# L0 edge pipeline: merged PSUM evacuations on the Activation engine, and the rstd scaling of gathered rows split between the Vector and Activation engines

A Trainium2 kernel in raw Bass, reviewed for correctness before it was run.

## The reference

~~~python
import numpy as np
import jax
import jax.numpy as jnp
def _softmax(x, axis=-1):
    return jax.nn.softmax(x, axis=axis)
def _gelu(x):
    return jax.nn.gelu(x, approximate=True)
def _silu(x):
    return jax.nn.silu(x)
def _sigmoid(x):
    return jax.nn.sigmoid(x)
def _layernorm(x, axis=-1, eps=1e-05):
    m = jnp.mean(x, axis=axis, keepdims=True)
    v = jnp.var(x, axis=axis, keepdims=True)
    return (x - m) / jnp.sqrt(v + eps)
def _scatter_add(tgt, idx, src, axis=0):
    return tgt.at[idx].add(src)
def _segment_sum(src, seg, n):
    return jax.ops.segment_sum(src, seg, n)
kernel_name = 'mk_gnn_resnorm_d4_gnn_r32_29bca6'
def setup_inputs(seed: int=0):
    np.random.seed(seed)
    _w = jnp.asarray
    def _rec_inputs():
        import jax
        import jax.numpy as jnp
        _gk = jax.random.key(seed)
        x = -0.0003713 + 1 * jax.random.normal(jax.random.fold_in(_gk, 1), (3125, 128), jnp.float32)
        src = jax.random.randint(jax.random.fold_in(_gk, 2), (100000,), 0, 3125, jnp.int32)
        dst = jnp.minimum((3125 * jax.random.uniform(jax.random.fold_in(_gk, 3), (100000,)) ** 2.0).astype(jnp.int32), 99999)
        _o = jnp.argsort(dst, stable=True)
        src = src[_o]
        dst = dst[_o]
        edge_attr_32 = 0.000189758 + 1.00013 * jax.random.normal(jax.random.fold_in(_gk, 12), (100000, 32), jnp.float32)
        edge_attr_64 = -5.3897e-05 + 0.999841 * jax.random.normal(jax.random.fold_in(_gk, 13), (100000, 64), jnp.float32)
        edge_weight = -0.000414295 + 0.999828 * jax.random.normal(jax.random.fold_in(_gk, 15), (100000,), jnp.float32)
        return (x, src, dst, edge_attr_32, edge_attr_64, edge_weight)
    x, src, dst, edge_attr_32, edge_attr_64, edge_weight = _rec_inputs()
    def _L0_gnn_setup():
        import jax, jax.numpy as jnp
        import numpy as np
        N = 3125
        E = 12500
        ND = 128
        ED = 64
        HD = 128
        EPS = 1e-05
        def _layernorm(x, g, b):
            m = x.mean(-1, keepdims=True)
            v = ((x - m) ** 2).mean(-1, keepdims=True)
            return (x - m) / jnp.sqrt(v + EPS) * g + b
        key = jax.random.key(seed)
        ks = jax.random.split(key, 16)
        def lin(k, fi, fo):
            s = 1.0 / np.sqrt(fi)
            kw, kb = jax.random.split(k)
            return (jax.random.uniform(kw, (fi, fo), jnp.float32, -s, s), jax.random.uniform(kb, (fo,), jnp.float32, -s, s))
        msg_w1, msg_b1 = lin(ks[3], 2 * ND + ED, HD)
        msg_w2, msg_b2 = lin(ks[4], HD, HD)
        upd_w1, upd_b1 = lin(ks[5], ND + HD, HD)
        upd_w2, upd_b2 = lin(ks[6], HD, ND)
        return {'node_feats': jax.random.normal(ks[0], (N, ND), jnp.float32), 'edge_feats': jax.random.normal(ks[1], (E, ED), jnp.float32), 'edge_index': jax.random.randint(ks[2], (2, E), 0, N, dtype=jnp.int32), 'msg_w1': msg_w1, 'msg_b1': msg_b1, 'ln1_g': jnp.ones((HD,), jnp.float32), 'ln1_b': jnp.zeros((HD,), jnp.float32), 'msg_w2': msg_w2, 'msg_b2': msg_b2, 'upd_w1': upd_w1, 'upd_b1': upd_b1, 'ln2_g': jnp.ones((HD,), jnp.float32), 'ln2_b': jnp.zeros((HD,), jnp.float32), 'upd_w2': upd_w2, 'upd_b2': upd_b2}
    _L0_gnn_all = _L0_gnn_setup()
    _L0_gnn_in = {k: v for k, v in _L0_gnn_all.items() if k in ('msg_w1', 'msg_b1', 'ln1_g', 'ln1_b', 'msg_w2', 'msg_b2', 'upd_w1', 'upd_b1', 'ln2_g', 'ln2_b', 'upd_w2', 'upd_b2')}
    del _L0_gnn_all
    def _L1_gnn_setup():
        import jax, jax.numpy as jnp
        import numpy as np
        N_NODES = 3125
        N_EDGES = 50000
        D_FEAT = 128
        key = jax.random.key(seed)
        k1, k2, k3, k4 = jax.random.split(key, 4)
        feat = jax.random.normal(k1, (N_NODES, D_FEAT), dtype=jnp.float32)
        edge_weight = jax.random.normal(k2, (N_EDGES,), dtype=jnp.float32)
        beta = jnp.ones((1,), dtype=jnp.float32)
        eps = jnp.zeros((1,), dtype=jnp.float32)
        src = jax.random.randint(k3, (N_EDGES,), 0, N_NODES, dtype=jnp.int64)
        dst = jax.random.randint(k4, (N_EDGES,), 0, N_NODES, dtype=jnp.int64)
        return {'feat': feat, 'edge_weight': edge_weight, 'beta': beta, 'eps': eps, 'src': src, 'dst': dst}
    _L1_gnn_all = _L1_gnn_setup()
    _L1_gnn_in = {k: v for k, v in _L1_gnn_all.items() if k in ('beta', 'eps')}
    del _L1_gnn_all
    def _L2_gnn_setup():
        import jax, jax.numpy as jnp
        import numpy as np
        N_NODES = 3125
        N_EDGES = 50000
        IN_DIM = 128
        OUT_DIM = 128
        EDGE_DIM = 32
        EPS = 1e-05
        def _layernorm(h, gamma, beta):
            mu = jnp.mean(h, axis=-1, keepdims=True)
            var = jnp.var(h, axis=-1, keepdims=True)
            return (h - mu) * jax.lax.rsqrt(var + EPS) * gamma + beta
        key = jax.random.key(seed)
        ks = jax.random.split(key, 10)
        hid = OUT_DIM * 2
        x = jax.random.normal(ks[0], (N_NODES, IN_DIM), dtype=jnp.float32)
        edge_index = jax.random.randint(ks[1], (2, N_EDGES), 0, N_NODES, dtype=jnp.int64)
        edge_attr = jax.random.normal(ks[2], (N_EDGES, EDGE_DIM), dtype=jnp.float32)
        W1 = jax.random.normal(ks[3], (IN_DIM + EDGE_DIM, hid), dtype=jnp.float32) / np.sqrt(IN_DIM + EDGE_DIM)
        b1 = jnp.zeros((hid,), jnp.float32)
        g1 = jnp.ones((hid,), jnp.float32)
        be1 = jnp.zeros((hid,), jnp.float32)
        W2 = jax.random.normal(ks[4], (hid, OUT_DIM), dtype=jnp.float32) / np.sqrt(hid)
        b2 = jnp.zeros((OUT_DIM,), jnp.float32)
        Wu = jax.random.normal(ks[5], (IN_DIM + OUT_DIM, OUT_DIM), dtype=jnp.float32) / np.sqrt(IN_DIM + OUT_DIM)
        bu = jnp.zeros((OUT_DIM,), jnp.float32)
        gu = jnp.ones((OUT_DIM,), jnp.float32)
        beu = jnp.zeros((OUT_DIM,), jnp.float32)
        return {'x': x, 'edge_index': edge_index, 'edge_attr': edge_attr, 'W1': W1, 'b1': b1, 'g1': g1, 'be1': be1, 'W2': W2, 'b2': b2, 'Wu': Wu, 'bu': bu, 'gu': gu, 'beu': beu}
    _L2_gnn_all = _L2_gnn_setup()
    _L2_gnn_in = {k: v for k, v in _L2_gnn_all.items() if k in ('W1', 'b1', 'g1', 'be1', 'W2', 'b2', 'Wu', 'bu', 'gu', 'beu')}
    del _L2_gnn_all
    def _L3_gnn_setup():
        import jax, jax.numpy as jnp
        import numpy as np
        N_NODES = 10000
        N_EDGES = 20000
        IN_CH = 128
        OUT_CH = 128
        key = jax.random.key(seed)
        k1, k2, k3, k4 = jax.random.split(key, 4)
        x = jax.random.normal(k1, (N_NODES, IN_CH), dtype=jnp.float32)
        edge_index = jax.random.randint(k2, (2, N_EDGES), 0, N_NODES, dtype=jnp.int64)
        bound = 1.0 / np.sqrt(2 * IN_CH)
        W = jax.random.uniform(k3, (OUT_CH, 2 * IN_CH), dtype=jnp.float32, minval=-bound, maxval=bound)
        b = jax.random.uniform(k4, (OUT_CH,), dtype=jnp.float32, minval=-bound, maxval=bound)
        return {'x': x, 'W': W, 'b': b, 'edge_index': edge_index}
    _L3_gnn_all = _L3_gnn_setup()
    _L3_gnn_in = {k: v for k, v in _L3_gnn_all.items() if k in ('W', 'b')}
    del _L3_gnn_all
    return {'x': x, 'src': src, 'dst': dst, 'edge_attr_32': edge_attr_32, 'edge_attr_64': edge_attr_64, 'edge_weight': edge_weight, 'L0_gnn_msg_w1': _L0_gnn_in['msg_w1'], 'L0_gnn_msg_b1': _L0_gnn_in['msg_b1'], 'L0_gnn_ln1_g': _L0_gnn_in['ln1_g'], 'L0_gnn_ln1_b': _L0_gnn_in['ln1_b'], 'L0_gnn_msg_w2': _L0_gnn_in['msg_w2'], 'L0_gnn_msg_b2': _L0_gnn_in['msg_b2'], 'L0_gnn_upd_w1': _L0_gnn_in['upd_w1'], 'L0_gnn_upd_b1': _L0_gnn_in['upd_b1'], 'L0_gnn_ln2_g': _L0_gnn_in['ln2_g'], 'L0_gnn_ln2_b': _L0_gnn_in['ln2_b'], 'L0_gnn_upd_w2': _L0_gnn_in['upd_w2'], 'L0_gnn_upd_b2': _L0_gnn_in['upd_b2'], 'L1_gnn_beta': _L1_gnn_in['beta'], 'L1_gnn_eps': _L1_gnn_in['eps'], 'L2_gnn_W1': _L2_gnn_in['W1'], 'L2_gnn_b1': _L2_gnn_in['b1'], 'L2_gnn_g1': _L2_gnn_in['g1'], 'L2_gnn_be1': _L2_gnn_in['be1'], 'L2_gnn_W2': _L2_gnn_in['W2'], 'L2_gnn_b2': _L2_gnn_in['b2'], 'L2_gnn_Wu': _L2_gnn_in['Wu'], 'L2_gnn_bu': _L2_gnn_in['bu'], 'L2_gnn_gu': _L2_gnn_in['gu'], 'L2_gnn_beu': _L2_gnn_in['beu'], 'L3_gnn_W': _L3_gnn_in['W'], 'L3_gnn_b': _L3_gnn_in['b']}
def reference(x, src, dst, edge_attr_32, edge_attr_64, edge_weight, L0_gnn_msg_w1, L0_gnn_msg_b1, L0_gnn_ln1_g, L0_gnn_ln1_b, L0_gnn_msg_w2, L0_gnn_msg_b2, L0_gnn_upd_w1, L0_gnn_upd_b1, L0_gnn_ln2_g, L0_gnn_ln2_b, L0_gnn_upd_w2, L0_gnn_upd_b2, L1_gnn_beta, L1_gnn_eps, L2_gnn_W1, L2_gnn_b1, L2_gnn_g1, L2_gnn_be1, L2_gnn_W2, L2_gnn_b2, L2_gnn_Wu, L2_gnn_bu, L2_gnn_gu, L2_gnn_beu, L3_gnn_W, L3_gnn_b):
    import jax
    import jax.numpy as jnp
    def _L0_gnn_ref(node_feats, edge_feats, edge_index, msg_w1, msg_b1, ln1_g, ln1_b, msg_w2, msg_b2, upd_w1, upd_b1, ln2_g, ln2_b, upd_w2, upd_b2):
        import jax, jax.numpy as jnp
        import numpy as np
        N = 3125
        E = 12500
        ND = 128
        ED = 64
        HD = 128
        EPS = 1e-05
        def _layernorm(x, g, b):
            m = x.mean(-1, keepdims=True)
            v = ((x - m) ** 2).mean(-1, keepdims=True)
            return (x - m) / jnp.sqrt(v + EPS) * g + b
        src, tgt = (edge_index[0], edge_index[1])
        src_bi = jnp.concatenate([src, tgt], 0)
        tgt_bi = jnp.concatenate([tgt, src], 0)
        ef_bi = jnp.concatenate([edge_feats, edge_feats], 0)
        mi = jnp.concatenate([node_feats[src_bi], node_feats[tgt_bi], ef_bi], 1)
        h = jax.nn.relu(_layernorm(mi @ msg_w1 + msg_b1, ln1_g, ln1_b)) @ msg_w2 + msg_b2
        agg = jax.ops.segment_sum(h, tgt_bi, num_segments=node_feats.shape[0])
        ui = jnp.concatenate([node_feats, agg], 1)
        upd = jax.nn.relu(_layernorm(ui @ upd_w1 + upd_b1, ln2_g, ln2_b)) @ upd_w2 + upd_b2
        return node_feats + upd
    def _L1_gnn_ref(feat, edge_weight, beta, eps, src, dst):
        import jax, jax.numpy as jnp
        import numpy as np
        N_NODES = 3125
        N_EDGES = 50000
        D_FEAT = 128
        n = feat.shape[0]
        norm = jnp.sqrt(jnp.sum(feat * feat, axis=-1, keepdims=True))
        norm_h = feat / jnp.maximum(norm, 1e-12)
        e = beta[0] * edge_weight
        seg_max = jax.ops.segment_max(e, src, num_segments=n)
        p = jnp.exp(e - seg_max[src])
        seg_sum = jax.ops.segment_sum(p, src, num_segments=n)
        p = p / seg_sum[src]
        msg = norm_h[src] * p[:, None]
        agg = jax.ops.segment_sum(msg, dst, num_segments=n)
        return (1.0 + eps[0]) * feat + agg
    def _L2_gnn_ref(x, edge_index, edge_attr, W1, b1, g1, be1, W2, b2, Wu, bu, gu, beu):
        import jax, jax.numpy as jnp
        import numpy as np
        N_NODES = 3125
        N_EDGES = 50000
        IN_DIM = 128
        OUT_DIM = 128
        EDGE_DIM = 32
        EPS = 1e-05
        def _layernorm(h, gamma, beta):
            mu = jnp.mean(h, axis=-1, keepdims=True)
            var = jnp.var(h, axis=-1, keepdims=True)
            return (h - mu) * jax.lax.rsqrt(var + EPS) * gamma + beta
        row, col = (edge_index[0], edge_index[1])
        msg_in = jnp.concatenate([x[row], edge_attr], axis=-1)
        h = msg_in @ W1 + b1
        h = jax.nn.gelu(_layernorm(h, g1, be1), approximate=False)
        msg = h @ W2 + b2
        agg = jax.ops.segment_sum(msg, col, num_segments=x.shape[0])
        u = jnp.concatenate([x, agg], axis=-1) @ Wu + bu
        u = jax.nn.gelu(_layernorm(u, gu, beu), approximate=False)
        return u + x
    def _L3_gnn_ref(x, W, b, edge_index):
        import jax, jax.numpy as jnp
        import numpy as np
        N_NODES = 10000
        N_EDGES = 20000
        IN_CH = 128
        OUT_CH = 128
        src, dst = (edge_index[0], edge_index[1])
        x_i = x[dst]
        x_j = x[src]
        feat = jnp.concatenate([x_i, x_j - x_i], axis=-1)
        msg = feat @ W.T + b
        out = jax.ops.segment_max(msg, dst, num_segments=x.shape[0])
        return jnp.where(jnp.isfinite(out), out, 0.0)
    edge_index = jnp.stack([src, dst])
    x = _layernorm(x + _L0_gnn_ref(x, edge_attr_64, edge_index, L0_gnn_msg_w1, L0_gnn_msg_b1, L0_gnn_ln1_g, L0_gnn_ln1_b, L0_gnn_msg_w2, L0_gnn_msg_b2, L0_gnn_upd_w1, L0_gnn_upd_b1, L0_gnn_ln2_g, L0_gnn_ln2_b, L0_gnn_upd_w2, L0_gnn_upd_b2), axis=-1)
    x = _layernorm(x + _L1_gnn_ref(x, edge_weight, L1_gnn_beta, L1_gnn_eps, src, dst), axis=-1)
    x = _layernorm(x + _L2_gnn_ref(x, edge_index, edge_attr_32, L2_gnn_W1, L2_gnn_b1, L2_gnn_g1, L2_gnn_be1, L2_gnn_W2, L2_gnn_b2, L2_gnn_Wu, L2_gnn_bu, L2_gnn_gu, L2_gnn_beu), axis=-1)
    x = _layernorm(x + _L3_gnn_ref(x, L3_gnn_W, L3_gnn_b, edge_index), axis=-1)
    return x
_drawn_inputs = setup_inputs
def setup_inputs(seed=0):
    import zlib
    import numpy as np
    out = dict(_drawn_inputs(seed))
    spreads = {'L0_gnn_ln1_g': (1.0, 0.2),
     'L0_gnn_ln1_b': (0.0, 0.411),
     'L0_gnn_ln2_g': (1.0, 0.2),
     'L0_gnn_ln2_b': (0.0, 0.363),
     'L2_gnn_b1': (0.0, 0.1),
     'L2_gnn_g1': (1.0, 0.2),
     'L2_gnn_be1': (0.0, 0.1),
     'L2_gnn_b2': (0.0, 0.1),
     'L2_gnn_bu': (0.0, 0.8),
     'L2_gnn_gu': (1.0, 0.2),
     'L2_gnn_beu': (0.0, 0.1)}
    factors = {'edge_attr_64': 3.768,
     'edge_weight': 6.197,
     'L0_gnn_msg_b1': 4.205,
     'L0_gnn_upd_b1': 55.77}
    for name, (base, spread) in spreads.items():
        noise = np.random.default_rng([zlib.crc32(name.encode()), seed]).standard_normal(out[name].shape)
        drawn = base * np.exp(spread * noise) if base else spread * noise
        out[name] = jnp.asarray(drawn.astype(out[name].dtype))
    for name, factor in factors.items():
        out[name] = (out[name] * factor).astype(out[name].dtype)
    return out
~~~

## The kernel before

This version passed the check below.

Parts that the change does not touch are left out, as marked.

~~~python
import concourse.bass as bass
from concourse import mybir
from contextlib import ExitStack
P = 128
N = 3125
NBLK = 25
NPAD = NBLK * P
DUMMY = NPAD - 1
E = 100000
NCH = 784
EP = NCH * P
CB = 4
NBAT = NCH // CB
NG = NBAT // 2
GE = 2 * CB * P
TR = NPAD + P
KT = 4
XW = 132
BIG = 3.0e38
MASK = 2.0 ** 120
MAGIC = float(0x5f3759df)
EPS = 1e-5
# ... lines 23 to 25 left out
ALU = mybir.AluOpType
ACT = mybir.ActivationFunctionType
AX = mybir.AxisListType.X
class Queues:
# ... lines 30 to 36 left out
    def sem(self, name):
        s = self.ctx.enter_context(self.nc.semaphore(name))
# ... lines 39 to 110 left out
def build(nc, A, out):
    with ExitStack() as ctx:
        Q = Queues(nc, ctx)
        op, dma = Q.op, Q.dma
        def sb(name, shape, dt=F32):
            return ctx.enter_context(nc.sbuf_tensor(name, [P] + shape, dt))
        def dram(name, shape, dt=F32):
            return nc.dram_tensor(name, shape, dt).ap()
        AW = 40400
        arena = Arena(sb("arena", [AW]), AW)
        PS = ctx.enter_context(nc.psum_tensor("PS", [P, 4096], F32))
        def bank(i, n=512):
            return PS[:, 512 * i:512 * i + n]
        ident = sb("ident", [P])
# ... lines 125 to 210 left out
        def bc(v, n=NBLK):
            return v.unsqueeze(1).to_broadcast([P, n, v.shape[1]])
        def bf(v, f=P):
            return v.unsqueeze(2).to_broadcast([P, v.shape[1], f])
        def flat(v):
            return v.rearrange("p a b -> p (a b)")
        PN = PS[:, 0:NPAD].rearrange("p (b f) -> p b f", f=P)
# ... lines 218 to 222 left out
        def transposed(src, dst):
# ... lines 224 to 228 left out
            step("act", lambda e: e.activation(dst, PN, ACT.Copy))
        def table(xT, w, width, T, big, bias=None):
            for b0 in range(0, NBLK, 13):
                nb_ = min(13, NBLK - b0)
# ... lines 233 to 244 left out
            load([lambda e: e.dma_start(T.rearrange("(b p) d -> p b d", p=P), big)])
        def rsqrt_steps(v, rs, h, a):
            def guess(e):
                e.tensor_scalar(h, v, -0.5, None, ALU.mult)
# ... lines 249 to 256 left out
            return steps
        def rsqrt(v, rs, h, a, *after):
            toks = list(after)
            for fn in rsqrt_steps(v, rs, h, a):
                toks = [op("dve", fn, *toks)]
            return toks[0]
        HALF = ((0, 12), (12, NBLK))
# ... lines 264 to 273 left out
        def turn(src):
# ... lines 275 to 280 left out
            return go
        def out_of_psum(dst, func=ACT.Copy, **kw):
            return on("act", lambda e, s: e.activation(dst[:, s, :], PN[:, s, :], func, **kw))
        def times(pairs):
# ... lines 285 to 346 left out
        def gather(sems, b, T, idx, dst, *after):
# ... lines 348 to 352 left out
            return tok
        def pipeline(stages):
            last = max(lag for lag, _ in stages)
            for i in range(NBAT + last):
# ... lines 357 to 371 left out
        def grow(v, g):
            return row(v[g * GE:(g + 1) * GE], GE)
        def backend(b, nh, psT, psB, s, Ob, H, rowsR, after_T, op0, op1, init, srcs=None):
            g, h0 = b // 2, (b % 2) * CB * P
            kr = rowsR[g % len(rowsR)][:, h0:h0 + CB * P]
# ... lines 377 to 381 left out
            put("scan", b, op("dve", scan, after_T, g0("kR", g), g0("scan", b - 1), g0("B", b - 2)))
        def backend2(b, nh, psB, s, Ob, H):
            def B(e):
                for c in range(CB):
# ... lines 386 to 402 left out
        def sort_by_destination(dI, dFt, sFt, wI, dPf):
            L = Queues(nc, ctx, "f_")
# ... lines 405 to 409 left out
            KW = EP // 8
# ... lines 411 to 444 left out
            J = 14
            FW = 99
            R = [arena.get(J, FW) for _ in range(2)]
            O = [arena.get(J * P) for _ in range(2)]
# ... lines 449 to 497 left out
        def edge_lists():
# ... lines 499 to 509 left out
            load([
# ... lines 511 to 519 left out
                lambda e: e.dma_start(cols[:, 0:1], A["L0_gnn_ln1_g"].rearrange("(n a) -> n a", a=1)),
                lambda e: e.dma_start(cols[:, 1:2], A["L0_gnn_ln1_b"].rearrange("(n a) -> n a", a=1)),
                lambda e: e.dma_start(beta[:, :], row(A["L1_gnn_beta"], 1)),
                lambda e: e.dma_start(epsc[:, :], row(A["L1_gnn_eps"], 1)),
# ... lines 524 to 530 left out
            step("dve", lambda e: e.tensor_reduce(small[:, 0, 0:1], kt, AX, ALU.add))
            step("pe", lambda e: e.matmul(PS[:, 0:1], onesF[:, :], small[:, 0, 0:1], start=True, stop=True))
            step("dve", lambda e: e.tensor_copy(flag[:, 1:2], PS[:, 0:1]))
            mark = arena.at
            sort_by_destination(dI, dFt, sFt, wI, dPf)
# ... lines 536 to 564 left out
            def tr_lists(e):
                for i in range(3):
                    for t in range(7):
                        o = 1024 * i + 112 * t + (64 if t >= 4 else 0)
                        ins = e.transpose(PS[:, o:o + 112], rows[0:112, i, t, :], ident[0:112, 0:112])
                return ins
            step("pe", tr_lists)
            def ev_lists(e):
                for i, d in enumerate((srcF, dstF, eF)):
                    e.tensor_copy(d[:, 0:448], PS[:, 1024 * i:1024 * i + 448])
                    ins = e.tensor_copy(d[:, 448:784], PS[:, 1024 * i + 512:1024 * i + 848])
                    if i == 0:
                        e.tensor_copy(srcI[:, 0:448], PS[:, 0:448])
                        e.tensor_copy(srcI[:, 448:784], PS[:, 512:848])
                return ins
            step("dve", ev_lists)
            def first_dst(e):
                e.matmul(PS[:, 3072:3584], onesF[0:1, :], dstF[0:1, 0:512], start=True, stop=True)
                return e.matmul(PS[:, 3584:3856], onesF[0:1, :], dstF[0:1, 512:784], start=True, stop=True)
            step("pe", first_dst)
            step("dve", lambda e: e.tensor_copy(sampB, PS[:, 3072:3856]))
            lists = state["last"]
            L0_tables()
# ... lines 588 to 611 left out
            def windows(e):
# ... lines 613 to 615 left out
                e.tensor_copy(d0I[:, :], d0B)
                return e.tensor_tensor(rel, dstF[:, :].rearrange("p (g c) -> p g c", c=8), bf(d0B, 8), ALU.subtract)
            step("dve", windows)
            step("dve", lambda e: e.tensor_scalar(out_w, rel, float(P), None, ALU.is_ge))
# ... lines 620 to 625 left out
            step("dve", lambda e: e.tensor_scalar(idxG[:, :], rel.rearrange("p g c -> p (g c)"), float(DUMMY), None,
                                                  ALU.add))
            step("pe", lambda e: e.matmul(PS[:, 4000:4001], onesF[:, :], small[:, 13, 0:1], start=True, stop=True))
            step("dve", lambda e: e.tensor_copy(flag[:, 0:1], PS[:, 4000:4001]))
            Q.wait("dve", [gathered])
            def within(e):
                for b in range(NBLK):
                    ins = e.tensor_scalar(sub[:, b, :], sub[:, b, :], nodeid[:, b:b + 1], 0.0, ALU.is_le, ALU.add,
                                          accum_out=small[:, 3, b:b + 1])
                return ins
            step("dve", within)
            step("dve", lambda e: e.scalar_tensor_tensor(out=small[:, 4, :], in0=small[:, 2, :], scalar=float(P),
                                                         in1=small[:, 3, :], op0=ALU.mult, op1=ALU.add))
            step("dve", lambda e: e.tensor_scalar(endI[:, :], small[:, 4, :], -1.0, 0.0, ALU.add, ALU.max))
        def degrees():
            with nc.allow_non_contiguous_dma(reason="3200 counts, once"):
                load([lambda e: e.dma_start(ubR[0:1].rearrange("(a b) -> a b", a=1), onep[0:1, 0:1]),
                      lambda e: e.dma_start(ubR[1:NPAD + 1].rearrange("(b p) -> p b", p=P), small[:, 4, :],
                                            allow_slow_non_contiguous=True)])
                load([lambda e: e.dma_start(small[:, 5, :], ubR[0:NPAD].rearrange("(b p) -> p b", p=P),
                                            allow_slow_non_contiguous=True)])
            step("dve", lambda e: e.tensor_tensor(deg[:, :], small[:, 4, :], small[:, 5, :], ALU.subtract))
            step("dve", lambda e: e.tensor_scalar(has[:, :], deg[:, :], 0.5, None, ALU.is_gt))
        def L0_tables():
            xT = arena.get(NBLK, P)
            big = arena.get(NBLK, 2 * P)
            center(W1ab[:, 0:P], P, P, 0)
            center(W1ab[:, P:2 * P], P, P, 1)
            center(We[0:65, 0:P], P, 65, 2)
            step("dve", lambda e: e.tensor_copy(We[0:65, P:2 * P], We[0:65, 0:P]))
            transposed(xn, xT)
            table(xT, W1ab[:, :], 2 * P, T0, big)
            swapped = T0b[0:NPAD, :].rearrange("(b p) d -> p b d", p=P)
            load([lambda e: e.dma_start(swapped[:, :, 0:P], big[:, :, P:2 * P]),
                  lambda e: e.dma_start(swapped[:, :, P:2 * P], big[:, :, 0:P])])
        def L0_edges():
            Q.barrier()
            arena.reset()
            NR = 8
            Gs = [arena.get(CB, 2 * P) for _ in range(NR)]
            eT = [arena.get(GE) for _ in range(3)]
            sR = [arena.get(GE) for _ in range(3)]
            wR = [arena.get(GE) for _ in range(3)]
            dR = [arena.get(GE) for _ in range(3)]
            kR = [arena.get(GE, dt=BF16) for _ in range(4)]
            Tw = [arena.get(2 * P) for _ in range(4)]
            OT = [arena.get(CB * P) for _ in range(2)]
            r1 = [arena.get(CB * P) for _ in range(2)]
            r2 = [arena.get(CB, P) for _ in range(2)]
            s1 = [arena.get(CB * P) for _ in range(2)]
            Ob = [arena.get(CB, P) for _ in range(2)]
            R2 = [arena.get(CB, P) for _ in range(2)]
            Sm = [arena.get(CB, P) for _ in range(6)]
            Vm = [arena.get(CB, P) for _ in range(2)]
            jl = arena.get(CB, P)
            ja = arena.get(2 * CB, P, dt=BF16)
            X2 = [arena.get(CB, XW) for _ in range(3)]
            cn = [arena.get(CB) for _ in range(8)]
            mF = [arena.get(CB) for _ in range(2)]
            iA = [arena.get(CB, dt=I32) for _ in range(10)]
            var = [arena.get(4 * CB) for _ in range(3)]
            rst = [arena.get(4 * CB) for _ in range(3)]
            nh_, na_ = arena.get(4 * CB), arena.get(4 * CB)
            mm = [arena.get(CB) for _ in range(4)]
            C2 = 2 * CB
            cb = [arena.get(C2) for _ in range(4)]
            mg = [arena.get(C2) for _ in range(4)]
            sg = [arena.get(C2) for _ in range(4)]
            OL = arena.get(C2, P)
            OH = arena.get(C2, NBLK)
            fst = arena.get(C2)
            RH = arena.get(C2, 2, NBLK)
            DM = [arena.get(C2 + 1, NBLK) for _ in range(2)]
            DS = [arena.get(C2 + 1, NBLK) for _ in range(2)]
            DX = arena.get(C2 + 1, NBLK)
            op("dve", lambda e: e.memset(DM[0][:, C2, :], -BIG))
            op("dve", lambda e: e.memset(DS[0][:, C2, :], 0.0))
            for x2 in X2:
                op("dve", lambda e, x2=x2: e.memset(x2[:, :, P:XW], 0.0))
            for t in eT:
                op("dve", lambda e, t=t: e.memset(t[64:65, :], 1.0))
            Q.barrier()
            state["last"] = None
            degrees()
            out_of_window = {}
            Q.q["pool"].append(lambda e: out_of_window.update(v=e.value_load(flag[0:1, 0:1], min_val=0,
                                                                             max_val=EP)))
            psC = PS[:, 0:1024]
            def L0_rows(b):
                if b % 2 == 0:
                    g = b // 2
                    put("eT", g, Q.dma_either("sp", e_sem[g % 3], *edge_features(0, 64, eT[g % 3][0:64, :], g * GE),
                                              g0("C", b - 5)))
                    put("sR", g, dma("sp", s_sem[g % 3], lambda e: e.dma_start(sR[g % 3], grow(sF, g)), g0("S1", b - 5)))
# ... lines 720 to 727 left out
            def L0_gather(b):
                put("gs", b, gather(gs_sem[0:NR], b, T0, srcI, Gs[b % NR], g0("T", b - NR)))
            def L0_outside(b):
                seen = dict(Q.seen["pool"])
                got = g0("gs", b)
                x = gx_sem[0]
                def go(e):
                    with e.If(out_of_window["v"] > 0):
                        e.wait_ge(Q.sems[got[0]], got[1])
                        for c in range(CB):
                            e.indirect_dma_start(
                                out=Gs[b % NR][:, c, :], out_offset=None, in_=T0b[:, :],
                                in_offset=bass.IndirectOffsetOnAxis(ap=idxG[:, CB * b + c:CB * b + c + 1], axis=0),
                                compute_op=ALU.add).then_inc(Q.sems[x], 16)
# ... lines 742 to 745 left out
            def L0_OT(b):
                g, h0 = b // 2, b % 2 * CB * P
                put("OT", b, op("dve", lambda e: e.tensor_scalar(OT[b % 2], dR[g % 3][:, h0:h0 + CB * P],
                                                                 wcol[:, g:g + 1], None, ALU.is_equal),
                                g0("dR", g), g0("C", b - 2)))
            def L0_C(b):
                g, h0 = b // 2, b % 2 * CB * P
                def C(e):
# ... lines 754 to 759 left out
                put("C", b, op("pe", C, g0("eT", g), g0("OT", b), g0("Tw", g), g0("t", b - 1)))
            def L0_t(b):
                t = Gs[b % NR]
                put("t", b, op("dve", lambda e: e.tensor_tensor(flat(t), flat(t), psC, ALU.add),
                               g0("gs", b), g0("gx", b), g0("C", b)))
            def L0_S1(b):
                g, h0 = b // 2, b % 2 * CB * P
                def S(e):
                    return e.tensor_tensor(Sm[b % 6], sR[g % 3][:, h0:h0 + CB * P].rearrange("p (c f) -> p c f", f=P),
                                           bf(srcF[:, CB * b:CB * b + CB]), ALU.is_equal)
                put("S1", b, op("dve", S, g0("sR", g), g0("SS", b - 6)))
            def L0_V(b):
                def V(e):
                    for c in range(CB):
                        ins = e.activation(Vm[b % 2][:, c, :], Sm[b % 6][:, c, :], ACT.Copy, bias=-MASK, scale=MASK,
                                           accum_out=cn[b % 8][:, c:c + 1])
                    return ins
                put("V", b, op("act", V, g0("S1", b), g0("ex", b - 2), g0("X", b - 8)))
            def L0_S2(b):
                g, h0 = b // 2, b % 2 * CB * P
# ... lines 780 to 798 left out
                if steps:
                    put("rs", b - 1, tok)
                    put("rs", b - 2, tok)
                sl = slice(CB * b, CB * b + CB)
                def S3(e):
# ... lines 804 to 810 left out
            def L0_sq(b):
                g, o, t = b // 2, b % 2 * CB, Gs[b % NR]
                def sq(e):
                    for c in range(CB):
                        for hh in range(2):
# ... lines 816 to 818 left out
                    return ins
                put("sq", b, op("act", sq, g0("t", b), g0("rs", 2 * g - 5), g0("sq", b - 1)))
            def L0_ex(b):
                g, o = b // 2, b % 2 * CB
                def ex(e):
                    for c in range(CB):
                        ins = e.activation(Vm[b % 2][:, c, :], Vm[b % 2][:, c, :], ACT.Exp,
                                           bias=mm[b % 4][:, c:c + 1], accum_out=sg[g % 4][:, o + c:o + c + 1])
                    return ins
                put("ex", b, op("act", ex, g0("S3", b), g0("S", b), g0("RH", 2 * g - 7)))
            def rs_steps(b):
                if b % 2 == 0 or b < 0:
                    return []
                v, r = var[b // 2 % 3], rst[b // 2 % 3]
                return [lambda e: e.tensor_scalar(v, v, 1.0 / P, EPS, ALU.mult, ALU.add)] + \
                    rsqrt_steps(v, r, nh_, na_)
            def rs_after(b):
                return [g0("sq", b), g0("D", b - 6)]
            def L0_rs(b):
                if b == NBAT - 1:
                    toks = rs_after(b)
                    for fn in rs_steps(b):
                        toks = [op("dve", fn, *toks)]
                    put("rs", b, toks[0])
                    put("rs", b - 1, toks[0])
            def L0_A(b):
                if b % 2 == 0:
                    return
                g = b // 2
                sl = slice(C2 * g, C2 * g + C2)
                def onehot(e):
                    e.tensor_tensor(OL, bc(iotaf[:, :], C2), bf(loF[:, sl]), ALU.is_equal)
                    e.tensor_tensor(OH, bc(iotaf[:, 0:NBLK], C2), bf(hiF[:, sl], NBLK), ALU.is_equal)
                    return e.tensor_scalar(fst, cb[g % 4], 0.5, None, ALU.is_lt)
                tok = op("dve", onehot, g0("Z", b - 2), g0("S", b), g0("RH", b - 2))
                tok = op("dve", lambda e: e.tensor_tensor(OH, OH, bf(fst, NBLK), ALU.mult), tok)
                def rh(e):
                    e.tensor_tensor(RH[:, :, 0, :], OH, bf(mg[g % 4], NBLK), ALU.mult)
                    return e.tensor_tensor(RH[:, :, 1, :], OH, bf(sg[g % 4], NBLK), ALU.mult)
                put("RH", b, op("dve", rh, tok, g0("ex", b)))
            def L0_Z(b):
                if b % 2 == 0:
                    return
                def Z(e):
                    for c in range(C2):
                        ins = e.matmul(bank(7)[:, c * 50:(c + 1) * 50], OL[:, c, :],
                                       RH[:, c, :, :].rearrange("p a b -> p (a b)"), start=True, stop=True)
                    return ins
                put("Z", b, op("pe", Z, g0("RH", b), g0("mul", b - 2)))
            zz = bank(7, 50 * C2).rearrange("p (c t n) -> p c t n", t=2, n=NBLK)
            def L0_dm(b):
                if b % 2 == 0:
                    return
                g = b // 2
                dm, dmn = DM[g % 2], DM[(g + 1) % 2]
                tok = op("dve", lambda e: e.tensor_scalar(dm[:, 0:C2, :], zz[:, :, 1, :], 0.5, -BIG, ALU.is_lt,
                                                          ALU.mult), g0("Z", b), g0("df", b - 4))
                tok = op("dve", lambda e: e.tensor_tensor(dm[:, 0:C2, :], dm[:, 0:C2, :], zz[:, :, 0, :], ALU.add),
                         tok)
                tok = op("dve", lambda e: e.tensor_reduce(dmn[:, C2, :], dm.rearrange("p s n -> p n s"), AX,
                                                          ALU.max), tok, g0("df", b - 2))
                put("df", b, op("dve", lambda e: e.tensor_tensor(DX, dm, bc(dmn[:, C2, :], C2 + 1), ALU.subtract),
                                tok, g0("mul", b - 2)))
            def L0_DX(b):
                if b % 2:
                    put("DX", b, op("act", lambda e: e.activation(DX, DX, ACT.Exp), g0("df", b)))
            def L0_mul(b):
                if b % 2 == 0:
                    return
                ds, dsn = DS[b // 2 % 2], DS[(b // 2 + 1) % 2]
                def mul(e):
                    e.tensor_tensor(ds[:, 0:C2, :], DX[:, 0:C2, :], zz[:, :, 1, :], ALU.mult)
                    return e.tensor_tensor(ds[:, C2, :], DX[:, C2, :], ds[:, C2, :], ALU.mult)
                put("mul", b, op("dve", mul, g0("DX", b), g0("red", b - 2)))
                put("red", b, op("dve", lambda e: e.tensor_reduce(dsn[:, C2, :], ds.rearrange("p s n -> p n s"), AX,
                                                                  ALU.add), g0("mul", b)))
            def L0_D(b):
                o = b % 2 * C2
                t = Gs[b % NR].rearrange("p c (h f) -> p (c h) f", h=2)
                put("D", b, op("dve", lambda e: e.tensor_tensor(t, t, bf(rst[b // 2 % 3][:, o:o + C2]), ALU.mult),
                               g0("rs", b), g0("sq", b)))
            def L0_T(b):
                t = Gs[b % NR]
                def T(e):
                    for c in range(CB):
                        for hh in range(2):
                            ins = e.transpose(bank(2 + hh)[:, c * P:(c + 1) * P], t[:, c, hh * P:(hh + 1) * P],
                                              ident[:, :])
                    return ins
                put("T", b, op("pe", T, g0("D", b), g0("r", b - 1)))
            def L0_r(b):
                def r(e):
                    e.activation(r1[b % 2], bank(2), ACT.Relu, bias=cols[:, 1:2], scale=cols[:, 0:1])
                    return e.activation(flat(r2[b % 2]), bank(3), ACT.Relu, bias=cols[:, 1:2], scale=cols[:, 0:1])
                put("r", b, op("act", r, g0("T", b), g0("scan", b - 2), g0("B", b - 2)))
            def L0_scan(b):
                g, h0 = b // 2, b % 2 * CB * P
                put("scan", b, op("dve", lambda e: e.tensor_tensor_scan(
                    s1[b % 2], kR[g % 4][:, h0:h0 + CB * P], r1[b % 2],
                    s1[(b - 1) % 2][:, CB * P - 1:CB * P] if b else 0.0, ALU.mult, ALU.add),
                    g0("r", b), g0("kR", g), g0("scan", b - 1), g0("B", b - 2)))
            def L0_B(b):
                def B(e):
                    for c in range(CB):
                        e.transpose(bank(4)[:, c * P:(c + 1) * P], s1[b % 2][:, c * P:(c + 1) * P], ident[:, :])
                    for c in range(CB):
                        ins = e.transpose(bank(5)[:, c * P:(c + 1) * P], r2[b % 2][:, c, :], ident[:, :])
                    return ins
                put("B", b, op("pe", B, g0("scan", b), g0("r", b), g0("O", b - 1), g0("R2", b - 1)))
            def L0_OR(b):
                put("R2", b, op("act", lambda e: e.activation(flat(R2[b % 2]), bank(5), ACT.Copy),
                                g0("B", b), g0("SS", b - 2)))
                put("O", b, op("act", lambda e: e.activation(flat(Ob[b % 2]), bank(4), ACT.Copy),
                               g0("B", b), g0("so", b - 2)))
                put("so", b, dma("sp", o_sem[b % 2], lambda e: e.dma_start(
                    H0[b * CB * P:(b + 1) * CB * P, :].rearrange("(c p) f -> p c f", p=P), Ob[b % 2]), g0("O", b)))
            def L0_SS(b):
                def SS(e):
                    for c in range(CB):
                        ins = e.matmul(bank(6)[:, c * P:(c + 1) * P], Sm[b % 6][:, c, :], R2[b % 2][:, c, :],
                                       start=True, stop=True)
                    return ins
                put("SS", b, op("pe", SS, g0("R2", b), g0("S1", b), g0("X", b - 1)))
            def L0_X(b):
                def X(e):
                    e.activation(X2[b % 3][:, :, P], cn[b % 8], ACT.Copy, bias=float(P), scale=1.0 / MASK)
                    return e.activation(X2[b % 3][:, :, 0:P], bank(6).rearrange("p (c f) -> p c f", f=P), ACT.Copy)
                put("X", b, op("act", X, g0("SS", b), g0("sc", b - 3)))
            def L0_scatter(b):
                toks = []
                for c in range(CB):
                    k = CB * b + c
                    prev = tk.get(("tab", k - KT))
                    tok = dma("pool", tab_sem[k % KT], lambda e, c=c, k=k: e.indirect_dma_start(
                        out=tabs[k % KT], out_offset=bass.IndirectOffsetOnAxis(ap=iA[b % 10][:, c:c + 1], axis=0),
                        in_=X2[b % 3][:, c, :], in_offset=None, compute_op=ALU.add), g0("X", b), g0("S4", b), prev)
                    put("tab", k, tok)
                    toks.append(tok)
                put("sc", b, toks)
            pipeline([(0, L0_rows), (9, L0_scatter), (8, L0_X), (3, L0_t), (8, L0_mul), (3, L0_V), (6, L0_T), (7, L0_B), (2, L0_C),
                      (2, L0_S1), (4, L0_ex), (6, L0_r), (7, L0_dm), (3, L0_S2), (7, L0_OR), (4, L0_rs), (6, L0_Z),
                      (5, L0_D), (5, L0_A), (3, L0_S4), (7, L0_SS), (3, L0_sq), (7, L0_DX), (1, L0_OT),
                      (6, L0_scan), (1, L0_outside), (0, L0_gather)])
            last = g0("red", NBAT - 1)
            op("dve", lambda e: e.tensor_copy(Mx[:, :], DM[NG % 2][:, C2, :]), last)
            op("dve", lambda e: e.tensor_copy(Sx[:, :], DS[NG % 2][:, C2, :]), last)
        def L0_nodes_L1_table():
            Q.barrier()
            arena.reset()
            state["last"] = None
            tk.clear()
            F, Y, Z = [arena.get(NBLK, P) for _ in range(3)]
            tb = [arena.get(NBLK, XW) for _ in range(KT)]
            xT, aT, Tb, xb = [arena.get(NBLK, P) for _ in range(4)]
            tX = arena.get(NBLK, XW)
            w2T, b2r, wM = arena.get(P), arena.get(P), arena.get(P)
            load([lambda e: e.dma_start(wA[:, 0:P], A["L0_gnn_msg_w2"][:, :]),
                  lambda e: e.dma_start(wA[:, P:2 * P], A["L0_gnn_upd_w2"][:, :]),
                  lambda e: e.dma_start(wB[:, 0:P], A["L0_gnn_upd_w1"][0:P, :]),
                  lambda e: e.dma_start(wB[:, P:2 * P], A["L0_gnn_upd_w1"][P:2 * P, :])] +
                 [lambda e, i=i, n=n: e.dma_start(cols[:, i:i + 1], A[n].rearrange("(n a) -> n a", a=1))
                  for i, n in ((4, "L0_gnn_msg_b2"), (5, "L0_gnn_ln2_g"), (6, "L0_gnn_ln2_b"))] +
                 [lambda e, i=i, n=n: e.dma_start(v_[:, i, 0:P], row(A[n], P)) for i, n in
                  ((1, "L0_gnn_upd_b1"), (4, "L0_gnn_upd_b2"))])
            tbs = ring("tbl", KT)
            loaded = [dma("sp", tbs[k], lambda e, k=k: e.dma_start(
                tb[k], tabs[k][0:NPAD, :].rearrange("(b p) d -> p b d", p=P))) for k in range(KT)]
            ends = gather_ends(H0, F)
            center(wB[:, 0:P], P, P, 0)
            center(wB[:, P:2 * P], P, P, 1)
            center(v_[:, 1, 0:P], P, P, 2)
            folded([wA[:, 0:P]], [w2T], wB[:, P:2 * P], [wM], cols[:, 4:5], b2r, v_[:, 0, 0:P])
            step("dve", lambda e: e.scalar_tensor_tensor(out=xb, in0=xn[:, :, :], scalar=2.0, in1=bc(v_[:, 4, 0:P]),
                                                         op0=ALU.mult, op1=ALU.add))
            prepared = state["last"]
            def tails(e):
                e.memset(tX[:, :, P + 1:XW], 0.0)
                return e.tensor_copy(tX[:, :, P], Mx[:, :])
            step("dve", tails)
            step("dve", lambda e: e.tensor_scalar(small[:, 3, :], Sx[:, :], 0.5, None, ALU.is_lt))
            step("dve", lambda e: e.tensor_tensor(small[:, 3, :], small[:, 3, :], Sx[:, :], ALU.add))
            for k in range(1, KT):
                state["last"] = op("dve", lambda e, k=k: e.tensor_tensor(tb[0], tb[0], tb[k], ALU.add),
                                   state["last"], loaded[0], loaded[k])
            step("dve", lambda e: e.tensor_tensor(small[:, 11, :], deg[:, :], tb[0][:, :, P], ALU.add))
            step("dve", lambda e: e.tensor_tensor(Tb, bc(v_[:, 0, 0:P]), bf(small[:, 11, :]), ALU.mult))
            step("dve", lambda e: e.tensor_tensor(Tb, Tb, bc(v_[:, 1, 0:P]), ALU.add))
            added, state["last"] = state["last"], prepared
# ... lines 1007 to 1009 left out
            halves([
                on("dve", lambda e, s: e.tensor_tensor(F[:, s, :], F[:, s, :], bf(has[:, s]), ALU.mult)),
                on("dve", lambda e, s: e.tensor_tensor(F[:, s, :], F[:, s, :], tb[0][:, s, 0:P], ALU.add)),
                turn(F), out_of_psum(aT), times([(xT, wB[:, 0:P]), (aT, wM)]),
                on("dve", lambda e, s: e.tensor_tensor(Y[:, s, :], PN[:, s, :], Tb[:, s, :], ALU.add))] +
                rstd(Y, Z) + [scaled(Y, Y, 9), turn(Y),
                out_of_psum(aT, ACT.Relu, scale=cols[:, 5:6], bias=cols[:, 6:7]), times([(aT, wA[:, P:2 * P])]),
                on("dve", lambda e, s: e.tensor_tensor(Y[:, s, :], PN[:, s, :], xb[:, s, :], ALU.add))] +
                norm_to_x(Y, Z) + [
# ... lines 1019 to 1024 left out
                on("dve", lambda e, s: e.reciprocal(small[:, 4, s], small[:, 2, s])),
                on("dve", lambda e, s: e.tensor_tensor(tX[:, s, 0:P], xn[:, s, :], bf(small[:, 4, s]), ALU.mult)),
                lambda a, b: load([lambda e: e.dma_start(stored[:, a:b, :], tX[:, a:b, :])])], ends)
        def L1_edges():
# ... lines 1029 to 1031 left out
            G = [arena.get(CB, XW) for _ in range(6)]
            kR = [arena.get(GE, dt=BF16) for _ in range(6)]
            s1 = [arena.get(1, CB * P) for _ in range(2)]
            Ob = [arena.get(CB, P) for _ in range(3)]
            pm = [arena.get(CB) for _ in range(4)]
            pp = [arena.get(CB) for _ in range(4)]
# ... lines 1038 to 1042 left out
            def cut_load(b):
                if b % 2 == 0:
                    g = b // 2
                    sl = slice(256 * g, 256 * g + 256)
                    put("eq", g, Q.dma_either("sp", e_sem[g % 2], lambda: unsorted["sp"] > 0,
                                              lambda e: e.dma_start(eq[g % 2], raw[0][:, sl]),
                                              lambda e: e.dma_start(eq[g % 2], raw[1][:, sl]),
                                              g0("r1", g - 2), g0("c1", g - 2)))
            def cut_1(b):
                if b % 2 == 0:
                    g = b // 2
                    put("c1", g, op("act", lambda e: e.activation(e3[g % 2][:, 0, :], eq[g % 2], ACT.Copy),
                                    g0("eq", g), g0("sS", g - 2)))
            def cut_r(b):
                if b % 2 == 0:
                    g = b // 2
                    put("r1", g, op("dve", lambda e: e.tensor_tensor(er[g % 2], eq[g % 2], e3[g % 2][:, 0, :],
                                                                     ALU.subtract), g0("c1", g), g0("c3", g - 2)))
            def cut_2(b):
                if b % 2 == 0:
                    g = b // 2
                    put("c2", g, op("act", lambda e: e.activation(e3[g % 2][:, 1, :], er[g % 2], ACT.Copy),
                                    g0("r1", g)))
            def cut_3(b):
                if b % 2 == 0:
# ... lines 1068 to 1079 left out
            def L1_front(b):
                put("pm", b, op("dve", lambda e: e.tensor_tensor(pm[b % 4], eF[:, CB * b:CB * b + CB],
                                                                 G[b % 6][:, :, P], ALU.subtract),
                                g0("gs", b), g0("p", b - 4)))
                put("p", b, op("act", lambda e: e.activation(pp[b % 4], pm[b % 4], ACT.Exp), g0("pm", b), g0("D", b - 4)))
                G_ = G[b % 6][:, :, 0:P]
                put("D", b, op("dve", lambda e: e.tensor_tensor(G_, G_, bf(pp[b % 4]), ALU.mult), g0("p", b)))
                def T(e):
                    for c in range(CB):
                        ins = e.transpose(bank(b % 3)[:, c * P:(c + 1) * P], G[b % 6][:, c, 0:P], ident[:, :])
                    return ins
                put("T", b, op("pe", T, g0("D", b), g0("gs", b), g0("scan", b - 3)))
            pipeline([(0, lambda b: rows_load(b, kR, keepR, 6)), (0, cut_load),
                      (4, lambda b: backend2(b, 1, bank(3), s1, Ob, H1)),
                      (3, lambda b: backend(b, 1, [bank(b % 3)], None, s1, Ob, H1, kR, g0("T", b), ALU.mult, ALU.add, 0.0)),
                      (2, L1_front), (6, cut_store), (2, cut_1), (3, cut_r), (4, cut_2), (5, cut_3),
                      (0, L1_load)])
        def L1_nodes_L2_table():
# ... lines 1098 to 1128 left out
            Y = arena.get(NBLK, P)
# ... lines 1130 to 1134 left out
        def L2_edges():
# ... lines 1136 to 1138 left out
            G = [arena.get(CB, 2 * P) for _ in range(10)]
# ... lines 1140 to 1170 left out
            def L2_sq(b):
                q, o, t = b // 4, b % 4 * CB, G[b % 10]
                def sq(e):
                    for c in range(CB):
                        ins = e.activation(ja[:, c, :], t[:, c, :], ACT.Square, accum_out=var[q % 3][:, o + c:o + c + 1])
# ... lines 1176 to 1212 left out
        def L2_nodes_L3_table():
# ... lines 1214 to 1217 left out
            F = arena.get(NBLK, 2 * P)
# ... lines 1219 to 1260 left out
        def L3_edges():
# ... lines 1262 to 1264 left out
            G = [arena.get(CB, P) for _ in range(6)]
# ... lines 1266 to 1332 left out
def kernel(**inputs):
# ... lines 1334 to 1346 left out
    W = a.pop("L3_gnn_W")
# ... lines 1348 to 1352 left out
    for name, v in arrays.items():
        feed[f"in_{name}"] = np.ascontiguousarray(v)
        A[name] = nc.dram_tensor(f"in_{name}", v.shape, mybir.dt.from_np(v.dtype), kind="ExternalInput").ap()
    out = nc.dram_tensor("out_x", (N, P), F32, kind="ExternalOutput").ap()
# ... lines 1357 to 1360 left out
~~~

## The change

The change rebalances the Vector and Activation engines in the first layer's edge loop. The two Relu evacuations of banks 2 and 3 become one 1024-element ACTIVATE into a shared tile `rr`, and the two copies of banks 4 and 5 become one into `OR`, which saves fixed per-instruction cost. The time freed on the Activation engine takes over three of the eight 128-wide rstd multiplies per batch through a new stage `L0_Da`, while `L0_D` keeps the other five on the Vector engine. `D` becomes a pair of tokens, so that later stages wait for both engines.

~~~diff
--- before.py
+++ after.py
@@ -669,13 +669,13 @@
             dR = [arena.get(GE) for _ in range(3)]
             kR = [arena.get(GE, dt=BF16) for _ in range(4)]
             Tw = [arena.get(2 * P) for _ in range(4)]
             OT = [arena.get(CB * P) for _ in range(2)]
-            r1 = [arena.get(CB * P) for _ in range(2)]
-            r2 = [arena.get(CB, P) for _ in range(2)]
+            rr = [arena.get(2 * CB, P) for _ in range(2)]
+            r1, r2 = [flat(r[:, 0:CB, :]) for r in rr], [r[:, CB:2 * CB, :] for r in rr]
             s1 = [arena.get(CB * P) for _ in range(2)]
-            Ob = [arena.get(CB, P) for _ in range(2)]
-            R2 = [arena.get(CB, P) for _ in range(2)]
+            OR = [arena.get(2 * CB, P) for _ in range(2)]
+            Ob, R2 = [r[:, 0:CB, :] for r in OR], [r[:, CB:2 * CB, :] for r in OR]
             Sm = [arena.get(CB, P) for _ in range(6)]
             Vm = [arena.get(CB, P) for _ in range(2)]
             jl = arena.get(CB, P)
             ja = arena.get(2 * CB, P, dt=BF16)
@@ -891,13 +891,22 @@
                     return e.tensor_tensor(ds[:, C2, :], DX[:, C2, :], ds[:, C2, :], ALU.mult)
                 put("mul", b, op("dve", mul, g0("DX", b), g0("red", b - 2)))
                 put("red", b, op("dve", lambda e: e.tensor_reduce(dsn[:, C2, :], ds.rearrange("p s n -> p n s"), AX,
                                                                   ALU.add), g0("mul", b)))
+            ND = 3
             def L0_D(b):
                 o = b % 2 * C2
+                t = Gs[b % NR].rearrange("p c (h f) -> p (c h) f", h=2)[:, 0:C2 - ND, :]
+                put("D", b, [g0("Da", b), op("dve", lambda e: e.tensor_tensor(
+                    t, t, bf(rst[b // 2 % 3][:, o:o + C2 - ND]), ALU.mult), g0("rs", b), g0("sq", b))])
+            def L0_Da(b):
+                o = b % 2 * C2
                 t = Gs[b % NR].rearrange("p c (h f) -> p (c h) f", h=2)
-                put("D", b, op("dve", lambda e: e.tensor_tensor(t, t, bf(rst[b // 2 % 3][:, o:o + C2]), ALU.mult),
-                               g0("rs", b), g0("sq", b)))
+                def scale(e):
+                    for k in range(C2 - ND, C2):
+                        ins = e.activation(t[:, k, :], t[:, k, :], ACT.Copy, scale=rst[b // 2 % 3][:, o + k:o + k + 1])
+                    return ins
+                put("Da", b, op("act", scale, g0("rs", b), g0("sq", b)))
             def L0_T(b):
                 t = Gs[b % NR]
                 def T(e):
                     for c in range(CB):
@@ -907,10 +916,10 @@
                     return ins
                 put("T", b, op("pe", T, g0("D", b), g0("r", b - 1)))
             def L0_r(b):
                 def r(e):
-                    e.activation(r1[b % 2], bank(2), ACT.Relu, bias=cols[:, 1:2], scale=cols[:, 0:1])
-                    return e.activation(flat(r2[b % 2]), bank(3), ACT.Relu, bias=cols[:, 1:2], scale=cols[:, 0:1])
+                    return e.activation(flat(rr[b % 2]), PS[:, 1024:2048], ACT.Relu, bias=cols[:, 1:2],
+                                        scale=cols[:, 0:1])
                 put("r", b, op("act", r, g0("T", b), g0("scan", b - 2), g0("B", b - 2)))
             def L0_scan(b):
                 g, h0 = b // 2, b % 2 * CB * P
                 put("scan", b, op("dve", lambda e: e.tensor_tensor_scan(
@@ -925,12 +934,12 @@
                         ins = e.transpose(bank(5)[:, c * P:(c + 1) * P], r2[b % 2][:, c, :], ident[:, :])
                     return ins
                 put("B", b, op("pe", B, g0("scan", b), g0("r", b), g0("O", b - 1), g0("R2", b - 1)))
             def L0_OR(b):
-                put("R2", b, op("act", lambda e: e.activation(flat(R2[b % 2]), bank(5), ACT.Copy),
-                                g0("B", b), g0("SS", b - 2)))
-                put("O", b, op("act", lambda e: e.activation(flat(Ob[b % 2]), bank(4), ACT.Copy),
-                               g0("B", b), g0("so", b - 2)))
+                tok = op("act", lambda e: e.activation(flat(OR[b % 2]), PS[:, 2048:3072], ACT.Copy),
+                         g0("B", b), g0("SS", b - 2), g0("so", b - 2))
+                put("R2", b, tok)
+                put("O", b, tok)
                 put("so", b, dma("sp", o_sem[b % 2], lambda e: e.dma_start(
                     H0[b * CB * P:(b + 1) * CB * P, :].rearrange("(c p) f -> p c f", p=P), Ob[b % 2]), g0("O", b)))
             def L0_SS(b):
                 def SS(e):
@@ -954,9 +963,9 @@
                         in_=X2[b % 3][:, c, :], in_offset=None, compute_op=ALU.add), g0("X", b), g0("S4", b), prev)
                     put("tab", k, tok)
                     toks.append(tok)
                 put("sc", b, toks)
-            pipeline([(0, L0_rows), (9, L0_scatter), (8, L0_X), (3, L0_t), (8, L0_mul), (3, L0_V), (6, L0_T), (7, L0_B), (2, L0_C),
+            pipeline([(0, L0_rows), (5, L0_Da), (9, L0_scatter), (8, L0_X), (3, L0_t), (8, L0_mul), (3, L0_V), (6, L0_T), (7, L0_B), (2, L0_C),
                       (2, L0_S1), (4, L0_ex), (6, L0_r), (7, L0_dm), (3, L0_S2), (7, L0_OR), (4, L0_rs), (6, L0_Z),
                       (5, L0_D), (5, L0_A), (3, L0_S4), (7, L0_SS), (3, L0_sq), (7, L0_DX), (1, L0_OT),
                       (6, L0_scan), (1, L0_outside), (0, L0_gather)])
             last = g0("red", NBAT - 1)
~~~

## The check

The check is the build for the chip, then a run in the instruction-level simulator with its race detector on. The run must end, and the outputs must be finite and agree with the reference within bounds. The ways it can end:

A. it passes
B. a data race: two accesses to the same memory (SBUF, PSUM or DRAM) that nothing orders, a PSUM bank conflict among them
C. a semaphore race: a wait that different increments can meet, or an increment or clear that is not ordered with a wait and can change what the wait sees
D. deadlock or hang: instructions wait on each other for ever, whether the build finds the cycle, the simulator stops, or the run times out
E. NaN or inf turns up in an output or on the way
F. wrong values: finite, but they differ from the reference by more than the check allows
G. a read of memory that was never written or still holds another tile's data, or an access out of bounds
H. the build refuses the kernel: no space, an operand or instruction that the hardware rules do not allow, or a check of the builder such as low-precision accumulation
I. the chip stops the program with an error

## The review, before the run

**Highest risk: `L0_Da` and its `rst` operand.** `L0_Da(b)` runs on the Activation engine and reads `rst[b // 2 % 3][:, o + k]`, which the Vector engine writes. The only ordering is `put("Da", b, op("act", scale, g0("rs", b), g0("sq", b)))`. A token exists only once its stage has been traced. Lookups such as `g0("D", b - 6)` at small `b`, and the sibling `tk.get(("tab", k - KT))`, indicate that an absent token means no wait. So trace order matters.

- `L0_S2` has lag 3 and runs `put("rs", b - 1, tok)` and `put("rs", b - 2, tok)`, when `steps` is non-empty. That happens at even `b`, because `rs_steps` is empty for an even argument and the pair finished is `b - 2, b - 1`.
- For odd b', `rs(b')` is recorded by `L0_S2(b' + 1)` in trip b' + 4. `L0_Da(b')` comes in trip b' + 5, so the token is there.
- For even b', `rs(b')` is recorded by `L0_S2(b' + 2)` in trip b' + 5. `L0_Da(b')` is traced in that same trip.
- Within a trip the list order decides. `(5, L0_Da)` is second, right after `L0_rows`; `(3, L0_S2)` is far later. The token is therefore missing for every even batch.
- `L0_D` has the same lag but stands after both `L0_S2` and `L0_rs`, so the old code always found it.
- The tail is the same. `L0_rs(NBAT-1)` records `rs(NBAT-2)` in trip NBAT + 3, after `L0_Da(NBAT-2)` was traced.

Concrete case: `Da(0)` is traced at trip 5, and the surviving wait is `sq(0)`. The Vector chain that writes `rst[0]` waits for `sq(1)` and is queued in trip 5 by `L0_S2(2)`. On the Activation queue `Da(0)` comes soon after `sq(1)`, so it can read columns 5 to 7 of `rst[0]` before the rsqrt chain has written them.

No other edge orders the read after the write. `rs_after(1)` is `sq(1)` and `D(-5)`; neither orders the write after `Da(0)`. No earlier Activation wait can name a Vector token that does not exist yet. The read is not ordered after the write.

For even batches from 6 on the stale content is the rstd of group g-3. For g = 0 it is whatever the arena held there, possibly never-written bytes. The results would also be wrong, but the race detector should object first.

**`D` as a list.** `put("D", b, [g0("Da", b), op(...)])` has the same form as the list stored for `sc`, which `L0_X` already passes as a dependency. `Da(b)` precedes `D(b)` in the trip. `L0_T` and `rs_after` therefore wait for both halves, so slot reuse of `rst` and `Gs` is covered.

**`Gs` slices.** `D` handles rows 0 to 4 and `Da` rows 5 to 7 of the eight; they are disjoint. `Da` follows `sq(b)`, which followed `t(b)`. Safe.

**`rr`.** One ACTIVATE reads `PS[:, 1024:2048]`, which is banks 2 and 3, after `T(b)`. `T(b+1)` waits for `r(b)`. Reuse two batches later waits for `scan(b - 2)` and `B(b - 2)`. Safe.

**`OR`.** It reads `PS[:, 2048:3072]` after `B(b)`. Reuse waits for `SS(b - 2)` and `so(b - 2)`, the union of the old waits. `B(b+1)` waits for `O` and `R2`, now one token. No cycle arises, since all these tokens come from earlier trips or, for `B(b)`, from earlier in the same trip.

**Layout and space.** `rr` and `OR` take the same 4096 words as the four old pairs. The `flat` slices are contiguous. An ACTIVATE across PSUM banks already occurs through `PN`.

**Operands.** A per-partition scale on ACTIVATE is ordinary, and Copy with an fp32 rstd changes numerics only by rounding.

**Semaphore counts.** `Da` adds one more Activation op per batch through the same `op` helper. No wait is ambiguous and nothing circular is added.

Least trust: the position of `(5, L0_Da)` in the stage list.

A 0.04, B 0.76, C 0.01, D 0.01, E 0.05, F 0.05, G 0.05, H 0.03, I 0.00

Forecast: B.

## The result

The version read memory that it had not written, or went out of bounds.

~~~text
RuntimeError: Attempt to read data for sbuf tensor arena (id: 6) accessed memory that's uninitialized
~~~

## The repair

A later version passed the same check. Against the failing version:

~~~diff
--- before.py
+++ after.py
@@ -958,21 +958,21 @@
                 for c in range(CB):
                     k = CB * b + c
                     prev = tk.get(("tab", k - KT))
                     tok = dma("pool", tab_sem[k % KT], lambda e, c=c, k=k: e.indirect_dma_start(
                         out=tabs[k % KT], out_offset=bass.IndirectOffsetOnAxis(ap=iA[b % 10][:, c:c + 1], axis=0),
                         in_=X2[b % 3][:, c, :], in_offset=None, compute_op=ALU.add), g0("X", b), g0("S4", b), prev)
                     put("tab", k, tok)
                     toks.append(tok)
                 put("sc", b, toks)
-            pipeline([(0, L0_rows), (5, L0_Da), (9, L0_scatter), (8, L0_X), (3, L0_t), (8, L0_mul), (3, L0_V), (6, L0_T), (7, L0_B), (2, L0_C),
+            pipeline([(0, L0_rows), (9, L0_scatter), (8, L0_X), (3, L0_t), (8, L0_mul), (3, L0_V), (6, L0_T), (7, L0_B), (2, L0_C),
                       (2, L0_S1), (4, L0_ex), (6, L0_r), (7, L0_dm), (3, L0_S2), (7, L0_OR), (4, L0_rs), (6, L0_Z),
-                      (5, L0_D), (5, L0_A), (3, L0_S4), (7, L0_SS), (3, L0_sq), (7, L0_DX), (1, L0_OT),
+                      (5, L0_Da), (5, L0_D), (5, L0_A), (3, L0_S4), (7, L0_SS), (3, L0_sq), (7, L0_DX), (1, L0_OT),
                       (6, L0_scan), (1, L0_outside), (0, L0_gather)])
             last = g0("red", NBAT - 1)
             op("dve", lambda e: e.tensor_copy(Mx[:, :], DM[NG % 2][:, C2, :]), last)
             op("dve", lambda e: e.tensor_copy(Sx[:, :], DS[NG % 2][:, C2, :]), last)
         def L0_nodes_L1_table():
             Q.barrier()
             arena.reset()
             state["last"] = None
             tk.clear()
~~~

## Why

**The fault.** The new stage `L0_Da` asks for its dependency before that dependency has been recorded. It multiplies rows 5 to 7 of a batch by `scale=rst[b // 2 % 3][:, o + k:o + k + 1]`. Its only order after the writer of `rst` is the first token in `put("Da", b, op("act", scale, g0("rs", b), g0("sq", b)))`. A token that is not yet in the table gives no wait: the lookup helper is left out, but lookups such as `g0("D", b - 6)` at small `b` imply it.

**Where the token is recorded.** For all but the last pair, `L0_S2` records it: `put("rs", b - 1, tok)` and `put("rs", b - 2, tok)`. Its condition `if steps:` holds at even `b` from 2 on, since `rs_steps` returns an empty list for an even or negative argument. The lines that compute `steps` are left out, but these two `put` lines and `L0_rs` for `NBAT - 1` fit no other reading.

A stage of lag l handles batch i - l in trip i, and stages of one trip run in list order.

- Odd batch 1: `L0_S2(2)` records `rs(1)` in trip 5. `L0_Da(1)` is traced in trip 6 and finds it.
- Even batch 0: `L0_S2(2)` records `rs(0)` in trip 5. `L0_Da(0)` is also in trip 5 and stands second in the list, before `(3, L0_S2)`. It finds nothing.
- Last even batch, 194 of 196: `L0_rs(195)` records `rs(194)` in trip 199, the trip of `L0_Da(194)`, again too late.

So all 98 even batches lose the wait.

**How the message comes about.** In trip 4 the Activation stages shown that have a batch are `V(1)`, `ex(0)` and `sq(1)`, in that order. In trip 5, of the stages shown, `Da(0)` is the next Activation instruction. Its surviving wait, `sq(0)`, was met long before. The Vector chain that fills `rst[0]` waits for `sq(1)`, then runs the scaling of `var` and the rsqrt steps one after another. `Da(0)` therefore reads columns 5 to 7 of `rst[0]` before their first write in this phase.

`rst` is carved from the arena, and the memsets shown in `L0_edges` touch only `DM`, `DS`, `X2` and `eT`. Nothing shown in `L0_edges` writes `rst` before the chain. The run stops at such a read: "Attempt to read data for sbuf tensor arena (id: 6) accessed memory that's uninitialized".

**The repair.** Its only edit moves `(5, L0_Da)` to just before `(5, L0_D)`. That place is after both `(3, L0_S2)` and `(4, L0_rs)`, so `g0("rs", b)` finds its token for every even batch, the last included. It is still ahead of `L0_D`, so `g0("Da", b)` inside `D`'s list is found too. This cures the fault: it restores a real wait and does not fill `rst` with a dummy value.

**What is not involved.** The merged tiles `rr` and `OR`, the two 1024-wide ACTIVATEs, the 5/3 split, and the list stored under `D` are all unchanged in the version that passes.

**Not settled.** The message names only the arena, not the instruction or offset. Batches 2 and 4 make the first reads of `rst[1]` and `rst[2]` in the same way. Which of the three raised the error depends on what earlier phases left in those words; the `Arena` class and most of those phases are left out. Whether the race detector would also have reported the pair is not run.

## On a chip

Yes: by the code, nothing orders the Activation read of `rst` after the Vector write in even batches, and the Trainium skill's page "Trainium Architecture — The Big Picture" says the engines run in parallel and synchronise only through semaphores. A chip would be expected to scale rows 5 to 7 by whatever the arena holds, which from batch 6 on can be the rstd of the group three earlier, giving wrong numbers without a stop; this was not run on a chip.

## The review in hindsight

The review named the cause exactly and chose another letter, B at 0.76, with only 0.05 on G. The deciding step was comparing the list position of `(5, L0_Da)` with `(3, L0_S2)` in the trip where both handle the same pair: "The token is therefore missing for every even batch."

A step that went wrong was the last one: "For g = 0 it is whatever the arena held there, possibly never-written bytes. The results would also be wrong, but the race detector should object first." That the race report would come before the check for unwritten memory was assumed.

The review's own timing pointed the other way. `Da(0)` follows `sq(1)` directly on the Activation queue, while the Vector chain starts only after `sq(1)` and needs several dependent ops. The read therefore runs first, before any write to `rst[0]` in this phase. `rst = [arena.get(4 * CB) for _ in range(3)]` is not among the buffers cleared by the memsets shown. A first use that runs ahead of its first write is a candidate for the unwritten-memory check at the read itself, so G deserved much more weight. What earlier phases left in those words could not be seen from the lines printed.

## What to carry to other kernels

Where dependencies are tokens looked up while the code is traced, and a lookup that finds nothing is not an error, a missing token silently drops the wait. When a stage is added to a software pipeline, write out for both parities and for the last batch in which trip, and at which list position, each token is recorded and looked up. When such a wait is lost, also ask which side runs first on the first trip: if the reader does, and nothing has initialised the buffer, an unwritten-memory error can come before any race report.
